# A change to a kernel

A Trainium2 kernel in Tile for eight cores. Each change is traced through the code before it is run; then its result is given, and at the end why.

## The inputs

From the reference program:

~~~python
kernel_name = 'mk_recurrent_d1_jaxref_r4_7b965c'
~~~

The reference program's inputs, by name, type and shape, before any split over the cores:

~~~text
L0_attn_x: bfloat16 [4, 1024, 256]
L0_attn_time_mix_k: bfloat16 [256]
L0_attn_time_mix_v: bfloat16 [256]
L0_attn_time_mix_r: bfloat16 [256]
L0_attn_time_decay: bfloat16 [256]
L0_attn_time_first: bfloat16 [256]
L0_attn_Wk: bfloat16 [256, 256]
L0_attn_Wv: bfloat16 [256, 256]
L0_attn_Wr: bfloat16 [256, 256]
L0_attn_Wo: bfloat16 [256, 256]
L0_attn_ln_w: bfloat16 [256]
L0_attn_ln_b: bfloat16 [256]
L0_ffn_router_weight: bfloat16 [8, 256]
L0_ffn_correction_bias: bfloat16 [8]
L0_ffn_w_gate: bfloat16 [8, 256, 128]
L0_ffn_w_up: bfloat16 [8, 256, 128]
L0_ffn_w_down: bfloat16 [8, 128, 256]
L0_ffn_sw_gate: bfloat16 [256, 128]
L0_ffn_sw_up: bfloat16 [256, 128]
L0_ffn_sw_down: bfloat16 [128, 256]
~~~

## The kernel

This version passes the check below.

~~~python
import contextlib
import concourse.bass as bass
from concourse import mybir
from concourse.libnrt import PhysicalAddress, get_dma_mask_from_physical, logical_to_physical_core_id
from concourse.masks import make_identity
F32 = mybir.dt.float32
BF = mybir.dt.bfloat16
ALU = mybir.AluOpType
AF = mybir.ActivationFunctionType
AX = mybir.AxisListType
ET = mybir.EngineType
EPS = 1e-5
def input_shard_spec():
    return {"L0_attn_x": (("core_a", "core_b"), "hbm", None)}
def route(arm, rank, engines):
    lg = arm.logical - arm.logical % 8 + rank
    pd = logical_to_physical_core_id(lg, arm.node_id_4, trn_type="TRN2")
    pa = PhysicalAddress.from_phys(pd, node_id=arm.node_id_4)
    free = get_dma_mask_from_physical(int(arm) % 128, pd)
    mine = [e for e in range(16) if free >> e & 1][:engines]
    assert len(mine) == engines
    return dict(pid=pa.pnc, routing_id=pa.rid, dma_engine_mask=sum(1 << e for e in mine))
def kernel(tc, ins, outs):
    nc = tc.nc
    with contextlib.ExitStack() as st:
        body(tc, nc, ins, outs[0], st)
def body(tc, nc, ins, out, st):
    V, S, P, T, Y = nc.vector, nc.scalar, nc.gpsimd, nc.tensor, nc.sync
    NE = 8
    x = ins["L0_attn_x"][:, :, :].flatten_outer_dims()
    cp = st.enter_context(tc.sbuf_pool(name="const", bufs=1))
    wk = st.enter_context(tc.sbuf_pool(name="work", bufs=4))
    pt = st.enter_context(tc.psum_pool(name="pt", bufs=2))
    pm = st.enter_context(tc.psum_pool(name="pm", bufs=4))
    pf = st.enter_context(tc.psum_pool(name="pf", bufs=2))
    dp = st.enter_context(tc.tile_pool(name="dram", bufs=1, space=bass.MemoryType.DRAM))
    st.enter_context(tc.manual_schedule(engines={ET.PE, ET.Activation, ET.DVE, ET.Pool, ET.SP}))
    def sb(shape, name, dt=F32):
        return cp.tile(shape, dt, name=name)
    stp = sb([128, 2], "stp")
    hal = sb([128, 2], "hal", BF)
    rec = sb([128, 8, 4, 256], "rec", BF)
    nh = sb([128, 2, 4], "nh")
    V.memset(nh[:], -0.5)
    P.memset(stp[:], 0.0)
    P.memset(hal[:], 0.0)
    cc = st.enter_context(tc.collective(replica_groups=[list(range(8))], shared_outs=[stp[:], hal[:], rec[:]], sems=6))
    wn = sb([128, 4, 2, 256], "wn", BF)
    vec = sb([128, 7, 2], "vec", BF)
    rwn = sb([8, 256], "rwn", BF)
    xt = sb([128, 4, 256], "xt", BF)
    cb = sb([128, 8], "cb", BF)
    sg, su = sb([128, 2, 128], "sg", BF), sb([128, 2, 128], "su", BF)
    wg, wu = sb([128, 8, 2, 128], "wg", BF), sb([128, 8, 2, 128], "wu", BF)
    sd, wd = sb([128, 256], "sd", BF), sb([128, 8, 256], "wd", BF)
    def ldw(i, nm):
        Y.dma_start(out=wn[:, i, :, :], in_=ins["L0_attn_" + nm][:, :].rearrange("(p k) c -> p k c", k=2))
    def ldv(i, nm):
        Y.dma_start(out=vec[:, i, :], in_=ins["L0_attn_" + nm][:].rearrange("(p k) -> p k", k=2))
    Y.dma_start(out=xt[:], in_=x.rearrange("(j p) c -> p j c", j=4))
    ldv(5, "time_decay")
    ldv(6, "time_first")
    Y.dma_start(out=rwn[:], in_=ins["L0_ffn_router_weight"][:, :])
    ldw(0, "Wk")
    ldv(0, "time_mix_k")
    ldv(1, "ln_w")
    ldv(2, "ln_b")
    Y.dma_start(out=cb[:], in_=ins["L0_ffn_correction_bias"][:].unsqueeze(0).broadcast_to([128, 8]))
    ldw(2, "Wr")
    ldv(3, "time_mix_r")
    ldw(1, "Wv")
    ldv(4, "time_mix_v")
    ldw(3, "Wo")
    junk = sb([128, 512], "junk", BF)
    V.memset(junk[:], 0.0)
    ident = sb([128, 128], "ident", BF)
    make_identity(nc, ident[:])
    ones = sb([128, 128], "ones", BF)
    P.memset(ones[:], 1.0)
    P.dma_start(out=sg[:], in_=ins["L0_ffn_sw_gate"][:, :].rearrange("(p k) i -> p k i", k=2))
    P.dma_start(out=su[:], in_=ins["L0_ffn_sw_up"][:, :].rearrange("(p k) i -> p k i", k=2))
    P.dma_start(out=wg[:], in_=ins["L0_ffn_w_gate"][:, :, :].rearrange("e (p k) i -> p e k i", k=2))
    P.dma_start(out=wu[:], in_=ins["L0_ffn_w_up"][:, :, :].rearrange("e (p k) i -> p e k i", k=2))
    P.dma_start(out=sd[:], in_=ins["L0_ffn_sw_down"][:, :])
    P.dma_start(out=wd[:], in_=ins["L0_ffn_w_down"][:, :, :].rearrange("e i h -> i e h"))
    dmy = sb([128, 1], "dmy")
    decay, first = sb([128, 2], "decay"), sb([128, 2], "first")
    S.activation(dmy[:], nh[:, 0, 0:1], AF.Exp)
    S.activation(decay[:], vec[:, 5, :], AF.Exp, scale=-1.0)
    S.activation(first[:], vec[:, 6, :], AF.Exp)
    S.activation(dmy[:], junk[:, 0:1], AF.Sqrt)
    warm = pm.tile([128, 512], F32, name="mm")
    def heat(n):
        for _ in range(n):
            T.matmul(warm[:], junk[:, 0:128], junk[:], start=True, stop=True)
    vf = sb([128, 7, 2], "vf")
    om = sb([128, 3, 2], "om")
    w1 = sb([128, 3, 2, 256], "w1", BF)
    w2 = sb([128, 3, 2, 256], "w2", BF)
    wo = sb([128, 2, 256], "wo", BF)
    def wT(i):
        ps = pt.tile([128, 2, 256], BF, name="tp")
        for k in range(2):
            for r in range(2):
                T.transpose(ps[:, k, r * 128:(r + 1) * 128], wn[:, i, r, k::2], ident[:])
        return ps
    vslot = {0: 0, 1: 4, 2: 3}
    def wev(i, ps, w, k, eng="S"):
        o, sc_ = (w1, vf[:, vslot[i], k:k + 1]) if w == 1 else (w2, om[:, i, k:k + 1])
        if eng == "S":
            S.activation(o[:, i, k, :], ps[:, k, :], AF.Identity, scale=sc_)
        else:
            V.tensor_scalar(o[:, i, k, :], ps[:, k, :], sc_, None, ALU.mult)
    def mixv(i):
        V.tensor_copy(vf[:, vslot[i], :], vec[:, vslot[i], :])
        V.tensor_scalar(om[:, i, :], vec[:, vslot[i], :], -1.0, 1.0, ALU.mult, ALU.add)
    heat(5)
    xps = pt.tile([128, 2, 512], BF, name="tp")
    for j in range(4):
        for k in range(2):
            T.transpose(xps[:, k, j * 128:(j + 1) * 128], xt[:, j, k::2], ident[:])
    rps = pf.tile([128, 2, 8], BF, name="ffn")
    for k in range(2):
        T.transpose(rps[:, k, :], rwn[:, k::2], ident[0:8, 0:8])
    kps = wT(0)
    heat(3)
    xT = sb([128, 2, 512], "xT", BF)
    S.copy(xT[:, :, 0:256], xps[:, :, 0:256])
    bst = sb([128, 4, 6], "bst")
    mv = sb([128, 4, 2], "mv")
    va = sb([128, 2, 4], "va")
    rs = sb([128, 2, 4], "rs")
    xn = sb([128, 4, 256], "xn", BF)
    xr = sb([128, 4, 256], "xr", BF)
    V.bn_stats(bst[:, 0, :], xt[:, 0, :])
    V.tensor_scalar(decay[:], decay[:], 1.0, None, ALU.add)
    V.bn_stats(bst[:, 1, :], xt[:, 1, :])
    V.bn_aggr(mv[:, 0, :], bst[:, 0, :])
    V.reciprocal(decay[:], decay[:])
    V.bn_stats(bst[:, 2, :], xt[:, 2, :])
    V.bn_aggr(mv[:, 1, :], bst[:, 1, :])
    V.bn_stats(bst[:, 3, :], xt[:, 3, :])
    V.bn_aggr(mv[:, 2, :], bst[:, 2, :])
    rwT = sb([128, 2, 8], "rwT", BF)
    V.tensor_copy(rwT[:], rps[:])
    V.bn_aggr(mv[:, 3, :], bst[:, 3, :])
    mixv(0)
    V.tensor_scalar(va[:, 0, :], mv[:, :, 1], EPS, None, ALU.add)
    V.tensor_scalar(va[:, 1, :], mv[:, :, 1], 1.0 + EPS, EPS * EPS, ALU.mult, ALU.add)
    S.activation(va[:], va[:], AF.Sqrt)
    S.activation(dmy[:], junk[:, 0:1], AF.Silu)
    V.tensor_copy(xT[:, :, 256:512], xps[:, :, 256:512])
    V.reciprocal(rs[:], va[:])
    rs1, rs2 = rs[:, 0, :], rs[:, 1, :]
    lg = pf.tile([128, 512], F32, name="ffn")
    for k in range(2):
        T.matmul(lg[:, 32:40], ones[:], rwT[:, k, :], start=(k == 0), stop=(k == 1))
    for j in range(4):
        for k in range(2):
            T.matmul(lg[:, j * 8:(j + 1) * 8], xT[:, k, j * 128:(j + 1) * 128], rwT[:, k, :], start=(k == 0), stop=(k == 1))
    rps_r = wT(2)
    rws, l1, sc, sfc = sb([128, 8], "rws"), sb([128, 4, 8], "l1"), sb([128, 4, 8], "sc"), sb([128, 4, 8], "sfc")
    l1r = sb([128, 4, 8], "l1r")
    bc_e = lambda ap: ap.unsqueeze(2).broadcast_to([128, 4, 8])
    bc_j = lambda ap: ap.unsqueeze(1).broadcast_to([128, 4, 8])
    def xr_(j):
        V.tensor_scalar(xr[:, j, :], xt[:, j, :], mv[:, j, 0:1], rs2[:, j:j + 1], ALU.subtract, ALU.mult)
    def xn_(j, eng=V):
        eng.tensor_scalar(xn[:, j, :], xt[:, j, :], mv[:, j, 0:1], rs1[:, j:j + 1], ALU.subtract, ALU.mult)
    xr_(0)
    V.tensor_copy(rws[:], lg[:, 32:40])
    xr_(1)
    V.tensor_tensor(l1[:], bc_j(rws[:]), bc_e(mv[:, 0:4, 0]), ALU.mult)
    xr_(2)
    V.tensor_tensor(l1[:], lg[:, 0:32].rearrange("p (j e) -> p j e", e=8), l1[:], ALU.subtract)
    xr_(3)
    V.scalar_tensor_tensor(l1[:], l1[:], 1e-20, bc_e(rs1[:, 0:4]), ALU.add, ALU.mult)
    S.activation(sc[:], l1[:], AF.Silu)
    xn_(3, P)
    wev(0, kps, 1, 0)
    wev(0, kps, 2, 0)
    wev(0, kps, 1, 1, "V")
    V.tensor_copy(vf[:, 1:3, :], vec[:, 1:3, :])
    V.reciprocal(l1r[:], l1[:])
    wev(0, kps, 2, 1, "V")
    aT = sb([128, 2, 512], "aT", BF)
    nT = sb([128, 2, 512], "nT", BF)
    arp = [pm.tile([128, 512], BF, name="mm") for k in range(2)]
    for j in range(4):
        for k in range(2):
            T.transpose(arp[k][:, j * 128:(j + 1) * 128], xr[:, j, k::2], ident[:])
    heat(3)
    S.activation(aT[:, 0, :], arp[0][:], AF.Identity, bias=vf[:, 2, 0:1], scale=vf[:, 1, 0:1])
    V.tensor_tensor(sc[:], sc[:], l1r[:], ALU.mult)
    V.tensor_scalar(aT[:, 1, :], arp[1][:], vf[:, 1, 1:2], vf[:, 2, 1:2], ALU.mult, ALU.add)
    hc = sb([128, 2], "hc", BF)
    S.copy(hc[:], aT[:, :, 511])
    for arm in tc.SwitchCoreId([ET.Pool], n=512):
        r = arm.logical % 8
        if r % 2 == 0:
            cc.remote_dma(hal[:], hc[:], remote_sem=cc.sems[0], **route(arm, r + 1, NE))
        else:
            cc.wait_inc(cc.sems[0], NE, acquire=[hal[:]])
    def kvr(i, ds):
        pss = [pm.tile([128, 512], F32, name="mm") for d in ds]
        for k in range(2):
            for d, ps in zip(ds, pss):
                dd = slice(d * 128, (d + 1) * 128)
                T.matmul(ps[:], w1[:, i, k, dd], aT[:, k, :], start=(k == 0), stop=False, skip_group_check=True)
                T.matmul(ps[:, 1:512], w2[:, i, k, dd], aT[:, k, 0:511], start=False, stop=False, skip_group_check=True)
        for d, ps in zip(ds, pss):
            for k in range(2):
                T.matmul(ps[:, 0:1], w2[:, i, k, d * 128:(d + 1) * 128], hal[:, k:k + 1], start=False, stop=(k == 1), skip_group_check=True)
        return pss
    vps = wT(1)
    K0, K1 = kvr(0, [0, 1])
    hi, sm = sb([128, 8, 2], "hi"), sb([128, 8, 2], "sm")
    gs, g2, gm = sb([128, 8], "gs"), sb([128, 8], "g2"), sb([128, 4, 2], "gm")
    mk, m8, mr = sb([128, 4, 8], "mk"), sb([128, 4, 8], "m8"), sb([128, 4, 8], "mr")
    e0, dn, comb = sb([128, 4, 8], "e0"), sb([128, 4], "dn"), sb([128, 4, 8], "comb", BF)
    V.tensor_tensor(sfc[:], sc[:], bc_j(cb[:]), ALU.add)
    xn_(0)
    s4 = sfc[:].rearrange("p j (g q t) -> p (j g) q t", g=2, q=2)
    V.tensor_tensor(hi[:], s4[:, :, :, 0], s4[:, :, :, 1], ALU.max)
    V.tensor_tensor(sm[:], s4[:, :, :, 0], s4[:, :, :, 1], ALU.add)
    xn_(1)
    V.tensor_tensor(gs[:], hi[:, :, 0], hi[:, :, 1], ALU.add)
    V.tensor_tensor(g2[:], sm[:, :, 0], sm[:, :, 1], ALU.max)
    xn_(2)
    V.tensor_tensor(gs[:], gs[:], g2[:], ALU.max)
    mixv(2)
    gsv = gs[:].rearrange("p (j g) -> p j g", g=2)
    V.tensor_tensor(gm[:, :, 0], gsv[:, :, 0], gsv[:, :, 1], ALU.is_ge)
    V.tensor_tensor(gm[:, :, 1], gsv[:, :, 0], gsv[:, :, 1], ALU.is_lt)
    wev(2, rps_r, 1, 0, "V")
    nps = pf.tile([128, 2, 512], BF, name="ffn")
    for j in range(4):
        for k in range(2):
            T.transpose(nps[:, k, j * 128:(j + 1) * 128], xn[:, j, k::2], ident[:])
    V.tensor_tensor(mk[:].rearrange("p j (g q) -> p (j g) q", g=2), sfc[:].rearrange("p j (g q) -> p (j g) q", g=2),
                    gm[:].rearrange("p j g -> p (j g)").unsqueeze(2).broadcast_to([128, 8, 4]), ALU.mult)
    wev(2, rps_r, 1, 1, "V")
    for j in range(4):
        V.max(m8[:, j, :], mk[:, j, :])
    wev(2, rps_r, 2, 0, "V")
    V.memset(m8[:, :, 2:8], 1e30)
    wev(2, rps_r, 2, 1, "V")
    for j in range(4):
        V.match_replace(out=mr[:, j, :], in_to_replace=m8[:, j, :], in_values=mk[:, j, :], imm_value=-1e30)
    mixv(1)
    V.scalar_tensor_tensor(e0[:], mr[:], -1e30, sc[:], ALU.is_equal, ALU.mult)
    wev(1, vps, 1, 0, "V")
    V.tensor_reduce(dn[:], e0[:], AX.X, ALU.add)
    V.tensor_copy(nT[:, 0, :], nps[:, 0, :])
    V.tensor_scalar(dn[:], dn[:], 1e-20, None, ALU.add)
    V.tensor_copy(nT[:, 1, :], nps[:, 1, :])
    V.reciprocal(dn[:], dn[:])
    wev(1, vps, 1, 1, "V")
    V.tensor_tensor(comb[:], e0[:], bc_e(dn[:]), ALU.mult)
    Kb, Kf = sb([128, 2, 512], "Kb", BF), sb([128, 2, 512], "Kf", BF)
    Sl = sb([128, 2, 512], "Sl")
    se = sb([128, 2], "se")
    S.activation(Kf[:, 0, :], K0[:], AF.Identity, scale=first[:, 0:1])
    S.activation(Kf[:, 1, :], K1[:], AF.Identity, scale=first[:, 1:2])
    def scan(o, d, init):
        V.tensor_tensor_scan(o, decay[:, d:d + 1].broadcast_to([128, 512]), Kf[:, d, :], init, ALU.mult, ALU.add)
    wev(1, vps, 2, 0, "V")
    scan(Sl[:, 0, :], 0, 0.0)
    cps = pf.tile([8, 512], BF, name="ffn")
    for j in range(4):
        T.transpose(cps[:, j * 128:(j + 1) * 128], comb[:, j, :], ident[:])
    cT = sb([8, 512], "cT", BF)
    S.copy(cT[:], cps[:])
    wev(1, vps, 2, 1)
    S.copy(Kb[:, 0, :], K0[:])
    S.copy(Kb[:, 1, :], K1[:])
    cd = dp.tile([4, 8, 128], BF, name="cd")
    Y.dma_start(out=cd[:].rearrange("j e t -> e j t"), in_=cT[:].rearrange("e (j t) -> e j t", j=4))
    cB = sb([128, 4, 8, 128], "cB", BF)
    for j in range(4):
        Y.dma_start(out=cB[:, j, :, :], in_=cd[j:j + 1, :, :].broadcast_to([128, 8, 128]))
    scan(Sl[:, 1, :], 1, 0.0)
    V.tensor_copy(se[:], Sl[:, :, 511])
    for arm in tc.SwitchCoreId([ET.Pool], n=512):
        r = arm.logical % 8
        if r % 2 == 0:
            cc.remote_dma(stp[:], se[:], remote_sem=cc.sems[1], **route(arm, r + 1, NE))
        else:
            cc.wait_inc(cc.sems[1], NE, acquire=[stp[:]])
    hhs = {}
    def gu(j, u):
        tsl = slice(j * 128, (j + 1) * 128)
        es = [8] if u == 2 else range(4 * u, 4 * u + 4)
        n = len(es)
        gp = pm.tile([128, 4, 128], F32, name="mm")
        up = pm.tile([128, 4, 128], F32, name="mm")
        for dst, w, ws in ((gp, wg, sg), (up, wu, su)):
            for q, e in enumerate(es):
                for k in range(2):
                    lw = ws[:, k, :] if e == 8 else w[:, e, k, :]
                    T.matmul(dst[:, q, :], lw, nT[:, k, tsl], start=(k == 0), stop=(k == 1))
        a = wk.tile([128, 4, 128], BF, name="a")
        S.activation(a[:, 0:n, :], gp[:, 0:n, :], AF.Silu)
        hh = wk.tile([128, 4, 128], BF, name="hh" if u < 2 else "hs")
        hhs[j, u] = hh
        return lambda: V.tensor_tensor(hh[:, 0:n, :], a[:, 0:n, :], up[:, 0:n, :], ALU.mult)
    def cmul(j, u, eng):
        hcb = wk.tile([128, 4, 128], BF, name="hcb")
        eng.tensor_tensor(hcb[:], hhs[j, u][:], cB[:, j, 4 * u:4 * u + 4, :], ALU.mult)
        hhs[j, u] = hcb
    ffns = {}
    def down(j):
        ffns[j] = pf.tile([128, 256], F32, name="ffn")
        for e in [8] + list(range(8)):
            hh = hhs[j, 2] if e == 8 else hhs[j, e // 4]
            T.matmul(ffns[j][:], hh[:, 0 if e == 8 else e % 4, :], sd[:] if e == 8 else wd[:, e, :], start=e == 8, stop=e == 7)
    Rb, RV = sb([128, 2, 512], "Rb", BF), sb([128, 2, 512], "RV", BF)
    S2, zz = sb([128, 2, 512], "S2", BF), sb([128, 2, 512], "zz", BF)
    def zfin(d):
        scan(S2[:, d, :], d, stp[:, d:d + 1])
        V.tensor_tensor(zz[:, d, :], S2[:, d, :], Kb[:, d, :], ALU.add)
        V.tensor_tensor(zz[:, d, :], zz[:, d, :], RV[:, d, :], ALU.mult)
    ss = {}
    def ymat(j):
        y = pt.tile([128, 256], F32, name="tp")
        for d in range(2):
            T.matmul(y[:], zz[:, d, j * 128:(j + 1) * 128], wo[:, d, :], start=(d == 0), stop=(d == 1))
        s = wk.tile([128, 256], BF, name="s")
        V.tensor_tensor(s[:], y[:], xn[:, j, :], ALU.add)
        ss[j] = s
    def fin(j):
        g = wk.tile([128, 256], BF, name="g")
        S.activation(g[:], ffns[j][:], AF.Silu)
        V.tensor_tensor(ss[j][:], ss[j][:], g[:], ALU.mult)
        V.tensor_tensor(rec[:, 0, j, :], ss[j][:], xt[:, j, :], ALU.add)
    def send(j):
        for arm in tc.SwitchCoreId([ET.Pool], n=512):
            r = arm.logical % 8
            if r:
                cc.remote_dma(rec[:, r, j, :], rec[:, 0, j, :], remote_sem=cc.sems[2 + j], **route(arm, 0, NE))
            else:
                cc.wait_inc(cc.sems[2 + j], 7 * NE, acquire=[rec[:, 1:8, j, :]])
    ov = out[:, :, :].flatten_outer_dims().rearrange("(r j p) c -> p r j c", r=8, j=4)
    def store(j):
        Y.dma_start(out=ov[:, :, j, :], in_=rec[:, :, j, :], cond=(pid_s == 0))
    pid_s = nc.sync.partition_id()
    R0, R1 = kvr(2, [0, 1])
    ops = pt.tile([128, 2, 256], BF, name="tp")
    for r in range(2):
        for k in range(2):
            T.transpose(ops[:, r, k * 128:(k + 1) * 128], wn[:, 3, k, r::2], ident[:])
    for d, ps in enumerate((R0, R1)):
        S.activation(Rb[:, d, :], ps[:], AF.Tanh, scale=0.5)
    S.mul(wo[:].rearrange("d r (p k) -> d r k p", k=2), ops[:].rearrange("d r (k p) -> d r k p", k=2), 0.5)
    gu(0, 0)()
    V0, V1 = kvr(1, [0, 1])
    for d, ps in enumerate((V0, V1)):
        V.scalar_tensor_tensor(RV[:, d, :], Rb[:, d, :], 1.0, ps[:], ALU.add, ALU.mult)
    gu(0, 1)()
    gu(0, 2)()
    zfin(0)
    gu(1, 0)()
    zfin(1)
    cmul(0, 0, P)
    cmul(0, 1, P)
    gu(1, 1)()
    gu(1, 2)()
    cmul(1, 0, P)
    cmul(1, 1, P)
    for j in range(4):
        down(j)
        ymat(j)
        if j + 2 < 4:
            for u in range(3):
                gu(j + 2, u)()
            cmul(j + 2, 0, P)
            cmul(j + 2, 1, P)
        fin(j)
        send(j)
        store(j)
~~~

## The check

Each version is built for the chip and then run in the instruction-level simulator with its race detector on. The run must end, and the outputs must be finite and agree with the reference within bounds. A version can fail by a data race, a semaphore race, a deadlock, NaN or inf, wrong values, a read of memory that it has not written, or a refusal by the build. The simulator fills memory that was never written with NaN and refuses most reads of bytes that still belong to an earlier tile. Tile gives a tile its slot at its first write; tiles of one tag take their slots in the order in which the code first writes them, while other ready work may be reordered; a deadlock over slots is found when the kernel is built. The race detector takes semaphore waits and drains, with what follows from them, as order. Queue order serves between TensorE's matmuls and transposes, except in the row-tile case below; on another engine it does not order a compute instruction's write after an earlier compute instruction's read, whatever the distance. It also counts as data races, when nothing orders them, two engines on one PSUM bank and 32-partition quadrant, reads included; two matmuls from different row tiles of one tiling mode into one bank and quadrant; and two Pool instructions in which different Q7 cores both read or both write the same 16 partitions, the cores being counted from each operand's start partition. A wait on an engine's compute instruction covers its earlier compute instructions. Most reads of SBUF or PSUM bytes last written under another tensor's name are refused, padding included.

## Change 1, to the kernel above

~~~diff
--- before.py
+++ after.py
@@ -29,7 +29,7 @@
     NE = 8
     x = ins["L0_attn_x"][:, :, :].flatten_outer_dims()
     cp = st.enter_context(tc.sbuf_pool(name="const", bufs=1))
-    wk = st.enter_context(tc.sbuf_pool(name="work", bufs=4))
+    wk = st.enter_context(tc.sbuf_pool(name="work", bufs=8))
     pt = st.enter_context(tc.psum_pool(name="pt", bufs=2))
     pm = st.enter_context(tc.psum_pool(name="pm", bufs=4))
     pf = st.enter_context(tc.psum_pool(name="pf", bufs=2))
@@ -40,36 +40,37 @@
     stp = sb([128, 2], "stp")
     hal = sb([128, 2], "hal", BF)
     rec = sb([128, 8, 4, 256], "rec", BF)
-    nh = sb([128, 2, 4], "nh")
-    V.memset(nh[:], -0.5)
     P.memset(stp[:], 0.0)
     P.memset(hal[:], 0.0)
     cc = st.enter_context(tc.collective(replica_groups=[list(range(8))], shared_outs=[stp[:], hal[:], rec[:]], sems=6))
-    wn = sb([128, 4, 2, 256], "wn", BF)
+    wn = [sb([128, 2, 256], f"wn{i}", BF) for i in range(4)]
     vec = sb([128, 7, 2], "vec", BF)
     rwn = sb([8, 256], "rwn", BF)
-    xt = sb([128, 4, 256], "xt", BF)
+    xt = [sb([128, 2, 256], f"xt{h}", BF) for h in range(2)]
+    xj = lambda j: xt[j // 2][:, j % 2, :]
     cb = sb([128, 8], "cb", BF)
     sg, su = sb([128, 2, 128], "sg", BF), sb([128, 2, 128], "su", BF)
     wg, wu = sb([128, 8, 2, 128], "wg", BF), sb([128, 8, 2, 128], "wu", BF)
     sd, wd = sb([128, 256], "sd", BF), sb([128, 8, 256], "wd", BF)
     def ldw(i, nm):
-        Y.dma_start(out=wn[:, i, :, :], in_=ins["L0_attn_" + nm][:, :].rearrange("(p k) c -> p k c", k=2))
+        Y.dma_start(out=wn[i][:], in_=ins["L0_attn_" + nm][:, :].rearrange("(p k) c -> p k c", k=2))
     def ldv(i, nm):
         Y.dma_start(out=vec[:, i, :], in_=ins["L0_attn_" + nm][:].rearrange("(p k) -> p k", k=2))
-    Y.dma_start(out=xt[:], in_=x.rearrange("(j p) c -> p j c", j=4))
-    ldv(5, "time_decay")
-    ldv(6, "time_first")
+    xv = x.rearrange("(h j p) c -> h p j c", h=2, j=2)
+    for h in range(2):
+        Y.dma_start(out=xt[h][:], in_=xv[h])
     Y.dma_start(out=rwn[:], in_=ins["L0_ffn_router_weight"][:, :])
     ldw(0, "Wk")
     ldv(0, "time_mix_k")
     ldv(1, "ln_w")
     ldv(2, "ln_b")
-    Y.dma_start(out=cb[:], in_=ins["L0_ffn_correction_bias"][:].unsqueeze(0).broadcast_to([128, 8]))
     ldw(2, "Wr")
     ldv(3, "time_mix_r")
     ldw(1, "Wv")
+    Y.dma_start(out=cb[:], in_=ins["L0_ffn_correction_bias"][:].unsqueeze(0).broadcast_to([128, 8]))
     ldv(4, "time_mix_v")
+    ldv(5, "time_decay")
+    ldv(6, "time_first")
     ldw(3, "Wo")
     junk = sb([128, 512], "junk", BF)
     V.memset(junk[:], 0.0)
@@ -77,216 +78,148 @@
     make_identity(nc, ident[:])
     ones = sb([128, 128], "ones", BF)
     P.memset(ones[:], 1.0)
+    P.dma_start(out=wg[:], in_=ins["L0_ffn_w_gate"][:, :, :].rearrange("e (p k) i -> p e k i", k=2))
+    P.dma_start(out=wu[:], in_=ins["L0_ffn_w_up"][:, :, :].rearrange("e (p k) i -> p e k i", k=2))
     P.dma_start(out=sg[:], in_=ins["L0_ffn_sw_gate"][:, :].rearrange("(p k) i -> p k i", k=2))
     P.dma_start(out=su[:], in_=ins["L0_ffn_sw_up"][:, :].rearrange("(p k) i -> p k i", k=2))
-    P.dma_start(out=wg[:], in_=ins["L0_ffn_w_gate"][:, :, :].rearrange("e (p k) i -> p e k i", k=2))
-    P.dma_start(out=wu[:], in_=ins["L0_ffn_w_up"][:, :, :].rearrange("e (p k) i -> p e k i", k=2))
     P.dma_start(out=sd[:], in_=ins["L0_ffn_sw_down"][:, :])
-    P.dma_start(out=wd[:], in_=ins["L0_ffn_w_down"][:, :, :].rearrange("e i h -> i e h"))
+    even = nc.vector.partition_id() % 2 == 0
     dmy = sb([128, 1], "dmy")
-    decay, first = sb([128, 2], "decay"), sb([128, 2], "first")
-    S.activation(dmy[:], nh[:, 0, 0:1], AF.Exp)
-    S.activation(decay[:], vec[:, 5, :], AF.Exp, scale=-1.0)
-    S.activation(first[:], vec[:, 6, :], AF.Exp)
     S.activation(dmy[:], junk[:, 0:1], AF.Sqrt)
     warm = pm.tile([128, 512], F32, name="mm")
     def heat(n):
         for _ in range(n):
             T.matmul(warm[:], junk[:, 0:128], junk[:], start=True, stop=True)
-    vf = sb([128, 7, 2], "vf")
-    om = sb([128, 3, 2], "om")
-    w1 = sb([128, 3, 2, 256], "w1", BF)
-    w2 = sb([128, 3, 2, 256], "w2", BF)
+    vf = sb([128, 2, 2], "vf")
+    mx = [sb([128, 2, 2], f"mx{i}") for i in range(3)]
+    ww = [sb([128, 2, 2, 256], f"ww{i}", BF) for i in range(3)]
     wo = sb([128, 2, 256], "wo", BF)
     def wT(i):
         ps = pt.tile([128, 2, 256], BF, name="tp")
         for k in range(2):
             for r in range(2):
-                T.transpose(ps[:, k, r * 128:(r + 1) * 128], wn[:, i, r, k::2], ident[:])
+                T.transpose(ps[:, k, r * 128:(r + 1) * 128], wn[i][:, r, k::2], ident[:])
         return ps
     vslot = {0: 0, 1: 4, 2: 3}
-    def wev(i, ps, w, k, eng="S"):
-        o, sc_ = (w1, vf[:, vslot[i], k:k + 1]) if w == 1 else (w2, om[:, i, k:k + 1])
+    def wev(i, ps, ks, eng):
+        for k in ks:
+            for w in range(2):
+                o, sc_ = ww[i][:, w, k, :], mx[i][:, w, k:k + 1]
+                if eng == "S":
+                    S.activation(o, ps[:, k, :], AF.Identity, scale=sc_)
+                else:
+                    V.tensor_scalar(o, ps[:, k, :], sc_, None, ALU.mult)
+    def mixv(i, eng):
         if eng == "S":
-            S.activation(o[:, i, k, :], ps[:, k, :], AF.Identity, scale=sc_)
+            S.copy(mx[i][:, 0, :], vec[:, vslot[i], :])
+            S.activation(mx[i][:, 1, :], vec[:, vslot[i], :], AF.Identity, scale=-1.0, bias=1.0)
         else:
-            V.tensor_scalar(o[:, i, k, :], ps[:, k, :], sc_, None, ALU.mult)
-    def mixv(i):
-        V.tensor_copy(vf[:, vslot[i], :], vec[:, vslot[i], :])
-        V.tensor_scalar(om[:, i, :], vec[:, vslot[i], :], -1.0, 1.0, ALU.mult, ALU.add)
-    heat(5)
-    xps = pt.tile([128, 2, 512], BF, name="tp")
-    for j in range(4):
-        for k in range(2):
-            T.transpose(xps[:, k, j * 128:(j + 1) * 128], xt[:, j, k::2], ident[:])
-    rps = pf.tile([128, 2, 8], BF, name="ffn")
-    for k in range(2):
-        T.transpose(rps[:, k, :], rwn[:, k::2], ident[0:8, 0:8])
-    kps = wT(0)
-    heat(3)
-    xT = sb([128, 2, 512], "xT", BF)
-    S.copy(xT[:, :, 0:256], xps[:, :, 0:256])
+            V.tensor_copy(mx[i][:, 0, :], vec[:, vslot[i], :])
+            V.tensor_scalar(mx[i][:, 1, :], vec[:, vslot[i], :], -1.0, 1.0, ALU.mult, ALU.add)
     bst = sb([128, 4, 6], "bst")
     mv = sb([128, 4, 2], "mv")
     va = sb([128, 2, 4], "va")
     rs = sb([128, 2, 4], "rs")
     xn = sb([128, 4, 256], "xn", BF)
     xr = sb([128, 4, 256], "xr", BF)
-    V.bn_stats(bst[:, 0, :], xt[:, 0, :])
-    V.tensor_scalar(decay[:], decay[:], 1.0, None, ALU.add)
-    V.bn_stats(bst[:, 1, :], xt[:, 1, :])
-    V.bn_aggr(mv[:, 0, :], bst[:, 0, :])
-    V.reciprocal(decay[:], decay[:])
-    V.bn_stats(bst[:, 2, :], xt[:, 2, :])
-    V.bn_aggr(mv[:, 1, :], bst[:, 1, :])
-    V.bn_stats(bst[:, 3, :], xt[:, 3, :])
-    V.bn_aggr(mv[:, 2, :], bst[:, 2, :])
+    xT = sb([128, 2, 512], "xT", BF)
     rwT = sb([128, 2, 8], "rwT", BF)
+    heat(5)
+    xps = pt.tile([128, 2, 512], BF, name="tp")
+    for h in range(2):
+        for j in (2 * h, 2 * h + 1):
+            for k in range(2):
+                T.transpose(xps[:, k, j * 128:(j + 1) * 128], xj(j)[:, k::2], ident[:])
+        S.copy(xT[:, :, h * 256:(h + 1) * 256], xps[:, :, h * 256:(h + 1) * 256])
+    rps = pf.tile([128, 2, 8], BF, name="ffn")
+    for k in range(2):
+        T.transpose(rps[:, k, :], rwn[:, k::2], ident[0:8, 0:8])
+    for j in range(4):
+        V.bn_stats(bst[:, j, :], xj(j))
+        if j:
+            V.bn_aggr(mv[:, j - 1, :], bst[:, j - 1, :])
     V.tensor_copy(rwT[:], rps[:])
     V.bn_aggr(mv[:, 3, :], bst[:, 3, :])
-    mixv(0)
     V.tensor_scalar(va[:, 0, :], mv[:, :, 1], EPS, None, ALU.add)
     V.tensor_scalar(va[:, 1, :], mv[:, :, 1], 1.0 + EPS, EPS * EPS, ALU.mult, ALU.add)
     S.activation(va[:], va[:], AF.Sqrt)
     S.activation(dmy[:], junk[:, 0:1], AF.Silu)
-    V.tensor_copy(xT[:, :, 256:512], xps[:, :, 256:512])
-    V.reciprocal(rs[:], va[:])
-    rs1, rs2 = rs[:, 0, :], rs[:, 1, :]
-    lg = pf.tile([128, 512], F32, name="ffn")
+    lg = pf.tile([128, 5, 8], F32, name="ffn")
     for k in range(2):
-        T.matmul(lg[:, 32:40], ones[:], rwT[:, k, :], start=(k == 0), stop=(k == 1))
+        T.matmul(lg[:, 4, :], ones[:], rwT[:, k, :], start=(k == 0), stop=(k == 1))
     for j in range(4):
         for k in range(2):
-            T.matmul(lg[:, j * 8:(j + 1) * 8], xT[:, k, j * 128:(j + 1) * 128], rwT[:, k, :], start=(k == 0), stop=(k == 1))
-    rps_r = wT(2)
+            T.matmul(lg[:, j, :], xT[:, k, j * 128:(j + 1) * 128], rwT[:, k, :], start=(k == 0), stop=(k == 1))
+    wps = wT(0)
     rws, l1, sc, sfc = sb([128, 8], "rws"), sb([128, 4, 8], "l1"), sb([128, 4, 8], "sc"), sb([128, 4, 8], "sfc")
     l1r = sb([128, 4, 8], "l1r")
     bc_e = lambda ap: ap.unsqueeze(2).broadcast_to([128, 4, 8])
     bc_j = lambda ap: ap.unsqueeze(1).broadcast_to([128, 4, 8])
     def xr_(j):
-        V.tensor_scalar(xr[:, j, :], xt[:, j, :], mv[:, j, 0:1], rs2[:, j:j + 1], ALU.subtract, ALU.mult)
-    def xn_(j, eng=V):
-        eng.tensor_scalar(xn[:, j, :], xt[:, j, :], mv[:, j, 0:1], rs1[:, j:j + 1], ALU.subtract, ALU.mult)
+        V.tensor_scalar(xr[:, j, :], xj(j), mv[:, j, 0:1], rs2[:, j:j + 1], ALU.subtract, ALU.mult)
+    def xn_(j):
+        V.tensor_scalar(xn[:, j, :], xj(j), mv[:, j, 0:1], rs1[:, j:j + 1], ALU.subtract, ALU.mult)
+    V.reciprocal(rs[:], va[:])
+    rs1, rs2 = rs[:, 0, :], rs[:, 1, :]
+    V.tensor_copy(rws[:], lg[:, 4, :])
     xr_(0)
-    V.tensor_copy(rws[:], lg[:, 32:40])
+    V.tensor_tensor(l1[:], bc_j(rws[:]), bc_e(mv[:, :, 0]), ALU.mult)
     xr_(1)
-    V.tensor_tensor(l1[:], bc_j(rws[:]), bc_e(mv[:, 0:4, 0]), ALU.mult)
+    V.tensor_tensor(l1[:], lg[:, 0:4, :], l1[:], ALU.subtract)
     xr_(2)
-    V.tensor_tensor(l1[:], lg[:, 0:32].rearrange("p (j e) -> p j e", e=8), l1[:], ALU.subtract)
+    V.scalar_tensor_tensor(l1[:], l1[:], 1e-20, bc_e(rs1), ALU.add, ALU.mult)
     xr_(3)
-    V.scalar_tensor_tensor(l1[:], l1[:], 1e-20, bc_e(rs1[:, 0:4]), ALU.add, ALU.mult)
+    mixv(0, "S")
+    wev(0, wps, [0], "S")
     S.activation(sc[:], l1[:], AF.Silu)
-    xn_(3, P)
-    wev(0, kps, 1, 0)
-    wev(0, kps, 2, 0)
-    wev(0, kps, 1, 1, "V")
-    V.tensor_copy(vf[:, 1:3, :], vec[:, 1:3, :])
-    V.reciprocal(l1r[:], l1[:])
-    wev(0, kps, 2, 1, "V")
+    wev(0, wps, [1], "S")
+    V.tensor_copy(vf[:], vec[:, 1:3, :])
+    xn_(0)
+    heat(2)
     aT = sb([128, 2, 512], "aT", BF)
     nT = sb([128, 2, 512], "nT", BF)
     arp = [pm.tile([128, 512], BF, name="mm") for k in range(2)]
     for j in range(4):
         for k in range(2):
             T.transpose(arp[k][:, j * 128:(j + 1) * 128], xr[:, j, k::2], ident[:])
-    heat(3)
-    S.activation(aT[:, 0, :], arp[0][:], AF.Identity, bias=vf[:, 2, 0:1], scale=vf[:, 1, 0:1])
-    V.tensor_tensor(sc[:], sc[:], l1r[:], ALU.mult)
-    V.tensor_scalar(aT[:, 1, :], arp[1][:], vf[:, 1, 1:2], vf[:, 2, 1:2], ALU.mult, ALU.add)
+    rps_r = wT(2)
+    for k in range(2):
+        V.tensor_scalar(aT[:, k, :], arp[k][:], vf[:, 0, k:k + 1], vf[:, 1, k:k + 1], ALU.mult, ALU.add)
     hc = sb([128, 2], "hc", BF)
-    S.copy(hc[:], aT[:, :, 511])
+    V.tensor_copy(hc[:], aT[:, :, 511])
+    V.reciprocal(l1r[:], l1[:])
     for arm in tc.SwitchCoreId([ET.Pool], n=512):
         r = arm.logical % 8
         if r % 2 == 0:
             cc.remote_dma(hal[:], hc[:], remote_sem=cc.sems[0], **route(arm, r + 1, NE))
         else:
             cc.wait_inc(cc.sems[0], NE, acquire=[hal[:]])
-    def kvr(i, ds):
-        pss = [pm.tile([128, 512], F32, name="mm") for d in ds]
-        for k in range(2):
-            for d, ps in zip(ds, pss):
+    P.dma_start(out=wd[:], in_=ins["L0_ffn_w_down"][:, :, :].rearrange("e i h -> i e h"))
+    mixv(2, "S")
+    wev(2, rps_r, [0, 1], "S")
+    decay, first = sb([128, 2], "decay"), sb([128, 2], "first")
+    tv, sl, sln = sb([128, 2, 2], "tv"), sb([128, 2, 2], "sl"), sb([128, 2, 2], "sln")
+    def kvr_main(i, pss, ks):
+        for k in ks:
+            for d, ps in enumerate(pss):
                 dd = slice(d * 128, (d + 1) * 128)
-                T.matmul(ps[:], w1[:, i, k, dd], aT[:, k, :], start=(k == 0), stop=False, skip_group_check=True)
-                T.matmul(ps[:, 1:512], w2[:, i, k, dd], aT[:, k, 0:511], start=False, stop=False, skip_group_check=True)
-        for d, ps in zip(ds, pss):
+                T.matmul(ps[:], ww[i][:, 0, k, dd], aT[:, k, :], start=(k == 0), stop=False, skip_group_check=True)
+                T.matmul(ps[:, 1:512], ww[i][:, 1, k, dd], aT[:, k, 0:511], start=False, stop=False, skip_group_check=True)
+    def kvr_halo(i, pss):
+        for d, ps in enumerate(pss):
             for k in range(2):
-                T.matmul(ps[:, 0:1], w2[:, i, k, d * 128:(d + 1) * 128], hal[:, k:k + 1], start=False, stop=(k == 1), skip_group_check=True)
-        return pss
+                T.matmul(ps[:, 0:1], ww[i][:, 1, k, d * 128:(d + 1) * 128], hal[:, k:k + 1], start=False, stop=(k == 1), skip_group_check=True)
+    Kp = [pm.tile([128, 512], F32, name="mm") for d in range(2)]
+    kvr_main(0, Kp, [0, 1])
     vps = wT(1)
-    K0, K1 = kvr(0, [0, 1])
-    hi, sm = sb([128, 8, 2], "hi"), sb([128, 8, 2], "sm")
-    gs, g2, gm = sb([128, 8], "gs"), sb([128, 8], "g2"), sb([128, 4, 2], "gm")
-    mk, m8, mr = sb([128, 4, 8], "mk"), sb([128, 4, 8], "m8"), sb([128, 4, 8], "mr")
-    e0, dn, comb = sb([128, 4, 8], "e0"), sb([128, 4], "dn"), sb([128, 4, 8], "comb", BF)
-    V.tensor_tensor(sfc[:], sc[:], bc_j(cb[:]), ALU.add)
-    xn_(0)
-    s4 = sfc[:].rearrange("p j (g q t) -> p (j g) q t", g=2, q=2)
-    V.tensor_tensor(hi[:], s4[:, :, :, 0], s4[:, :, :, 1], ALU.max)
-    V.tensor_tensor(sm[:], s4[:, :, :, 0], s4[:, :, :, 1], ALU.add)
-    xn_(1)
-    V.tensor_tensor(gs[:], hi[:, :, 0], hi[:, :, 1], ALU.add)
-    V.tensor_tensor(g2[:], sm[:, :, 0], sm[:, :, 1], ALU.max)
-    xn_(2)
-    V.tensor_tensor(gs[:], gs[:], g2[:], ALU.max)
-    mixv(2)
-    gsv = gs[:].rearrange("p (j g) -> p j g", g=2)
-    V.tensor_tensor(gm[:, :, 0], gsv[:, :, 0], gsv[:, :, 1], ALU.is_ge)
-    V.tensor_tensor(gm[:, :, 1], gsv[:, :, 0], gsv[:, :, 1], ALU.is_lt)
-    wev(2, rps_r, 1, 0, "V")
     nps = pf.tile([128, 2, 512], BF, name="ffn")
-    for j in range(4):
-        for k in range(2):
+    for k in range(2):
+        for j in range(4):
             T.transpose(nps[:, k, j * 128:(j + 1) * 128], xn[:, j, k::2], ident[:])
-    V.tensor_tensor(mk[:].rearrange("p j (g q) -> p (j g) q", g=2), sfc[:].rearrange("p j (g q) -> p (j g) q", g=2),
-                    gm[:].rearrange("p j g -> p (j g)").unsqueeze(2).broadcast_to([128, 8, 4]), ALU.mult)
-    wev(2, rps_r, 1, 1, "V")
-    for j in range(4):
-        V.max(m8[:, j, :], mk[:, j, :])
-    wev(2, rps_r, 2, 0, "V")
-    V.memset(m8[:, :, 2:8], 1e30)
-    wev(2, rps_r, 2, 1, "V")
-    for j in range(4):
-        V.match_replace(out=mr[:, j, :], in_to_replace=m8[:, j, :], in_values=mk[:, j, :], imm_value=-1e30)
-    mixv(1)
-    V.scalar_tensor_tensor(e0[:], mr[:], -1e30, sc[:], ALU.is_equal, ALU.mult)
-    wev(1, vps, 1, 0, "V")
-    V.tensor_reduce(dn[:], e0[:], AX.X, ALU.add)
-    V.tensor_copy(nT[:, 0, :], nps[:, 0, :])
-    V.tensor_scalar(dn[:], dn[:], 1e-20, None, ALU.add)
-    V.tensor_copy(nT[:, 1, :], nps[:, 1, :])
-    V.reciprocal(dn[:], dn[:])
-    wev(1, vps, 1, 1, "V")
-    V.tensor_tensor(comb[:], e0[:], bc_e(dn[:]), ALU.mult)
-    Kb, Kf = sb([128, 2, 512], "Kb", BF), sb([128, 2, 512], "Kf", BF)
-    Sl = sb([128, 2, 512], "Sl")
-    se = sb([128, 2], "se")
-    S.activation(Kf[:, 0, :], K0[:], AF.Identity, scale=first[:, 0:1])
-    S.activation(Kf[:, 1, :], K1[:], AF.Identity, scale=first[:, 1:2])
-    def scan(o, d, init):
-        V.tensor_tensor_scan(o, decay[:, d:d + 1].broadcast_to([128, 512]), Kf[:, d, :], init, ALU.mult, ALU.add)
-    wev(1, vps, 2, 0, "V")
-    scan(Sl[:, 0, :], 0, 0.0)
-    cps = pf.tile([8, 512], BF, name="ffn")
-    for j in range(4):
-        T.transpose(cps[:, j * 128:(j + 1) * 128], comb[:, j, :], ident[:])
-    cT = sb([8, 512], "cT", BF)
-    S.copy(cT[:], cps[:])
-    wev(1, vps, 2, 1)
-    S.copy(Kb[:, 0, :], K0[:])
-    S.copy(Kb[:, 1, :], K1[:])
-    cd = dp.tile([4, 8, 128], BF, name="cd")
-    Y.dma_start(out=cd[:].rearrange("j e t -> e j t"), in_=cT[:].rearrange("e (j t) -> e j t", j=4))
-    cB = sb([128, 4, 8, 128], "cB", BF)
-    for j in range(4):
-        Y.dma_start(out=cB[:, j, :, :], in_=cd[j:j + 1, :, :].broadcast_to([128, 8, 128]))
-    scan(Sl[:, 1, :], 1, 0.0)
-    V.tensor_copy(se[:], Sl[:, :, 511])
-    for arm in tc.SwitchCoreId([ET.Pool], n=512):
-        r = arm.logical % 8
-        if r % 2 == 0:
-            cc.remote_dma(stp[:], se[:], remote_sem=cc.sems[1], **route(arm, r + 1, NE))
-        else:
-            cc.wait_inc(cc.sems[1], NE, acquire=[stp[:]])
+    kvr_halo(0, Kp)
+    Rp = [pm.tile([128, 512], F32, name="mm") for d in range(2)]
+    kvr_main(2, Rp, [0, 1])
+    kvr_halo(2, Rp)
     hhs = {}
     def gu(j, u):
         tsl = slice(j * 128, (j + 1) * 128)
@@ -315,10 +248,111 @@
             hh = hhs[j, 2] if e == 8 else hhs[j, e // 4]
             T.matmul(ffns[j][:], hh[:, 0 if e == 8 else e % 4, :], sd[:] if e == 8 else wd[:, e, :], start=e == 8, stop=e == 7)
     Rb, RV = sb([128, 2, 512], "Rb", BF), sb([128, 2, 512], "RV", BF)
-    S2, zz = sb([128, 2, 512], "S2", BF), sb([128, 2, 512], "zz", BF)
-    def zfin(d):
-        scan(S2[:, d, :], d, stp[:, d:d + 1])
-        V.tensor_tensor(zz[:, d, :], S2[:, d, :], Kb[:, d, :], ALU.add)
+    SS, zz = sb([128, 2, 512], "SS", BF), sb([128, 2, 512], "zz", BF)
+    hi, sm = sb([128, 8, 2], "hi"), sb([128, 8, 2], "sm")
+    gs, g2, gm = sb([128, 8], "gs"), sb([128, 8], "g2"), sb([128, 4, 2], "gm")
+    mk, m8, mr = sb([128, 4, 8], "mk"), sb([128, 4, 8], "m8"), sb([128, 4, 8], "mr")
+    e0, dn, comb = sb([128, 4, 8], "e0"), sb([128, 4], "dn"), sb([128, 4, 8], "comb", BF)
+    V.tensor_tensor(sc[:], sc[:], l1r[:], ALU.mult)
+    xn_(1)
+    V.tensor_tensor(sfc[:], sc[:], bc_j(cb[:]), ALU.add)
+    s4 = sfc[:].rearrange("p j (g q t) -> p (j g) q t", g=2, q=2)
+    xn_(2)
+    V.tensor_tensor(hi[:], s4[:, :, :, 0], s4[:, :, :, 1], ALU.max)
+    V.tensor_tensor(sm[:], s4[:, :, :, 0], s4[:, :, :, 1], ALU.add)
+    xn_(3)
+    V.tensor_tensor(gs[:], hi[:, :, 0], hi[:, :, 1], ALU.add)
+    V.tensor_tensor(g2[:], sm[:, :, 0], sm[:, :, 1], ALU.max)
+    mixv(1, "V")
+    V.tensor_tensor(gs[:], gs[:], g2[:], ALU.max)
+    gsv = gs[:].rearrange("p (j g) -> p j g", g=2)
+    V.tensor_scalar(tv[:], vec[:, 5:7, :], 1e-20, None, ALU.add)
+    V.tensor_tensor(gm[:, :, 0], gsv[:, :, 0], gsv[:, :, 1], ALU.is_ge)
+    V.tensor_tensor(gm[:, :, 1], gsv[:, :, 0], gsv[:, :, 1], ALU.is_lt)
+    S.activation(sl[:], tv[:], AF.Silu)
+    S.activation(sln[:], tv[:], AF.Silu, scale=-1.0)
+    wev(1, vps, [0], "V")
+    V.tensor_tensor(mk[:].rearrange("p j (g q) -> p (j g) q", g=2), sfc[:].rearrange("p j (g q) -> p (j g) q", g=2),
+                    gm[:].rearrange("p j g -> p (j g)").unsqueeze(2).broadcast_to([128, 8, 4]), ALU.mult)
+    V.tensor_copy(nT[:, 0, :], nps[:, 0, :])
+    for j in range(4):
+        V.max(m8[:, j, :], mk[:, j, :])
+    V.tensor_copy(nT[:, 1, :], nps[:, 1, :])
+    V.memset(m8[:, :, 2:8], 1e30)
+    V.reciprocal(decay[:], tv[:, 0, :])
+    V.reciprocal(first[:], sln[:, 1, :])
+    for j in range(4):
+        V.match_replace(out=mr[:, j, :], in_to_replace=m8[:, j, :], in_values=mk[:, j, :], imm_value=-1e30)
+    V.tensor_tensor(decay[:], sl[:, 0, :], decay[:], ALU.mult)
+    V.scalar_tensor_tensor(first[:], sl[:, 1, :], -1.0, first[:], ALU.mult, ALU.mult)
+    Kb, Kf = sb([128, 2, 512], "Kb", BF), sb([128, 2, 512], "Kf", BF)
+    for d in range(2):
+        S.activation(Kf[:, d, :], Kp[d][:], AF.Identity, scale=first[:, d:d + 1])
+        S.copy(Kb[:, d, :], Kp[d][:])
+    for d in range(2):
+        S.activation(Rb[:, d, :], Rp[d][:], AF.Tanh, scale=0.5)
+    V.scalar_tensor_tensor(e0[:], mr[:], -1e30, sc[:], ALU.is_equal, ALU.mult)
+    wev(1, vps, [1], "V")
+    V.tensor_reduce(dn[:], e0[:], AX.X, ALU.add)
+    V.tensor_scalar(dn[:], dn[:], 1e-20, None, ALU.add)
+    V.reciprocal(dn[:], dn[:])
+    V.tensor_tensor(comb[:], e0[:], bc_e(dn[:]), ALU.mult)
+    hh00 = gu(0, 0)
+    hh01 = gu(0, 1)
+    cps = pt.tile([8, 512], BF, name="tp")
+    for j in range(4):
+        T.transpose(cps[:, j * 128:(j + 1) * 128], comb[:, j, :], ident[:])
+    cT = sb([8, 512], "cT", BF)
+    S.copy(cT[:], cps[:])
+    cd = dp.tile([4, 8, 128], BF, name="cd")
+    Y.dma_start(out=cd[:].rearrange("j e t -> e j t"), in_=cT[:].rearrange("e (j t) -> e j t", j=4))
+    cB = sb([128, 4, 8, 128], "cB", BF)
+    for j in range(4):
+        Y.dma_start(out=cB[:, j, :, :], in_=cd[j:j + 1, :, :].broadcast_to([128, 8, 128]))
+    Vp = [pf.tile([128, 512], F32, name="ffn") for d in range(2)]
+    kvr_main(1, Vp, [0, 1])
+    kvr_halo(1, Vp)
+    hh02 = gu(0, 2)
+    se = sb([128, 2], "se")
+    def scan(d, init):
+        V.tensor_tensor_scan(SS[:, d, :], decay[:, d:d + 1].broadcast_to([128, 512]), Kf[:, d, :], init, ALU.mult, ALU.add)
+    with tc.If(even):
+        scan(0, 0.0)
+    hh00()
+    hh01()
+    with tc.If(even):
+        scan(1, 0.0)
+        V.tensor_copy(se[:], SS[:, :, 511])
+    for arm in tc.SwitchCoreId([ET.Pool], n=512):
+        r = arm.logical % 8
+        if r % 2 == 0:
+            cc.remote_dma(stp[:], se[:], remote_sem=cc.sems[1], **route(arm, r + 1, NE))
+        else:
+            cc.wait_inc(cc.sems[1], NE, acquire=[stp[:]])
+    hh02()
+    hh10 = gu(1, 0)
+    for d in range(2):
+        V.scalar_tensor_tensor(RV[:, d, :], Rb[:, d, :], 1.0, Vp[d][:], ALU.add, ALU.mult)
+    ops = pt.tile([128, 2, 256], BF, name="tp")
+    for r in range(2):
+        for k in range(2):
+            T.transpose(ops[:, r, k * 128:(k + 1) * 128], wn[3][:, k, r::2], ident[:])
+    S.mul(wo[:].rearrange("d r (p k) -> d r k p", k=2), ops[:].rearrange("d r (k p) -> d r k p", k=2), 0.5)
+    hh10()
+    gu(1, 1)()
+    gu(1, 2)()
+    with tc.If(even == 0):
+        for d in range(2):
+            scan(d, stp[:, d:d + 1])
+    cmul(0, 0, P)
+    cmul(0, 1, P)
+    cmul(1, 0, P)
+    cmul(1, 1, P)
+    for u in range(3):
+        gu(2, u)()
+    for d in range(2):
+        V.tensor_tensor(zz[:, d, :], SS[:, d, :], Kb[:, d, :], ALU.add)
+    for d in range(2):
         V.tensor_tensor(zz[:, d, :], zz[:, d, :], RV[:, d, :], ALU.mult)
     ss = {}
     def ymat(j):
@@ -332,7 +366,7 @@
         g = wk.tile([128, 256], BF, name="g")
         S.activation(g[:], ffns[j][:], AF.Silu)
         V.tensor_tensor(ss[j][:], ss[j][:], g[:], ALU.mult)
-        V.tensor_tensor(rec[:, 0, j, :], ss[j][:], xt[:, j, :], ALU.add)
+        V.tensor_tensor(rec[:, 0, j, :], ss[j][:], xj(j), ALU.add)
     def send(j):
         for arm in tc.SwitchCoreId([ET.Pool], n=512):
             r = arm.logical % 8
@@ -341,40 +375,28 @@
             else:
                 cc.wait_inc(cc.sems[2 + j], 7 * NE, acquire=[rec[:, 1:8, j, :]])
     ov = out[:, :, :].flatten_outer_dims().rearrange("(r j p) c -> p r j c", r=8, j=4)
+    pid_s = nc.sync.partition_id()
     def store(j):
         Y.dma_start(out=ov[:, :, j, :], in_=rec[:, :, j, :], cond=(pid_s == 0))
-    pid_s = nc.sync.partition_id()
-    R0, R1 = kvr(2, [0, 1])
-    ops = pt.tile([128, 2, 256], BF, name="tp")
-    for r in range(2):
-        for k in range(2):
-            T.transpose(ops[:, r, k * 128:(k + 1) * 128], wn[:, 3, k, r::2], ident[:])
-    for d, ps in enumerate((R0, R1)):
-        S.activation(Rb[:, d, :], ps[:], AF.Tanh, scale=0.5)
-    S.mul(wo[:].rearrange("d r (p k) -> d r k p", k=2), ops[:].rearrange("d r (k p) -> d r k p", k=2), 0.5)
-    gu(0, 0)()
-    V0, V1 = kvr(1, [0, 1])
-    for d, ps in enumerate((V0, V1)):
-        V.scalar_tensor_tensor(RV[:, d, :], Rb[:, d, :], 1.0, ps[:], ALU.add, ALU.mult)
-    gu(0, 1)()
-    gu(0, 2)()
-    zfin(0)
-    gu(1, 0)()
-    zfin(1)
-    cmul(0, 0, P)
-    cmul(0, 1, P)
-    gu(1, 1)()
-    gu(1, 2)()
-    cmul(1, 0, P)
-    cmul(1, 1, P)
-    for j in range(4):
-        down(j)
-        ymat(j)
-        if j + 2 < 4:
-            for u in range(3):
-                gu(j + 2, u)()
-            cmul(j + 2, 0, P)
-            cmul(j + 2, 1, P)
+    def tail(j):
         fin(j)
         send(j)
         store(j)
+    down(0)
+    ymat(0)
+    cmul(2, 0, P)
+    cmul(2, 1, P)
+    tail(0)
+    for u in range(3):
+        gu(3, u)()
+    down(1)
+    ymat(1)
+    cmul(3, 0, V)
+    cmul(3, 1, V)
+    tail(1)
+    ymat(2)
+    down(2)
+    tail(2)
+    ymat(3)
+    down(3)
+    tail(3)
~~~

### Trace

1. Hunks, in diff order.
   - `wk` bufs go from 4 to 8 (tags a, hh, hs, hcb, s, g).
   - `nh` and its memset go. `wn` becomes four tiles and `xt` two tiles of [128,2,256], read through `xj`. The loads are reordered.
   - Pool loads are reordered, and the `wd` load moves after the first core switch.
   - `even` is a new Vector register condition. The Exp activations go.
   - `vf`, `om`, `w1`, `w2` become `vf` [128,2,2], `mx[i]`, `ww[i]`. `mixv` gains an engine argument.
   - The front is reordered: `xps` is evacuated in halves, `lg` is [128,5,8], Pool's `xn_` moves to Vector, and `aT` and `hc` are made on Vector.
   - `kvr` splits into `kvr_main` and `kvr_halo`. The tiles are `Kp`, `Rp` (pm) and `Vp` (pf), and `cps` moves to pt.
   - `decay` and `first` come from Silu ratios.
   - `Sl` and `S2` merge into `SS` (BF), written under `tc.If(even)` or `tc.If(even == 0)`.
   - The tail is unrolled by hand, with `cmul(3, …, V)`.

2. Input layout. `"(h j p) c -> h p j c", h=2, j=2` puts token (2h+j)·128+p at partition p of `xt[h]`. For j=3, `xj(3)` is `xt[1][:, 1, :]`, rows 384..511, as before. Each `wn[i]` is written whole by one DMA and read as `wn[i][:, r, k::2]`, including `wn[3][:, k, r::2]` for `ops`. No reader of the old names or of `nh` remains.

3. Coefficients. `vf[:] = vec[:, 1:3, :]`, so index 0 is `ln_w` and index 1 is `ln_b`. `aT` uses `vf[:, 0, k]` as multiplier and `vf[:, 1, k]` as addend, matching the former slots 1 and 2. `mx[i][:, 0]` is the mix and `mx[i][:, 1]` is one minus it. `vslot` still maps 0, 1, 2 to 0, 4, 3. `mixv(0,"S")` and `mixv(2,"S")` precede their `wev` on Scalar, and `mixv(1,"V")` precedes `wev(1, vps, …, "V")`. The Trainium skill (ScalarE page) gives ACTIVATE as func(scale·in+bias) with immediates or pointers, so `scale=-1.0, bias=1.0` is a legal form.

4. Does the Silu form reproduce decay and first? With t = td + 1e-20, `sl` = t·σ(t), and `decay` = sl·(1/t) = σ(td), which equals the old 1/(1+exp(−td)). For first, `sln` = −t·σ(−t) and `first` = −sl/sln = σ(t)/σ(−t) = exp(t). At td = 0, t = 1e-20, sl is about 5e-21, the reciprocal is 1e20 and the quotient is 0.5. `first` is 5e-21 · 2e20 = 1. `tv` is F32, so neither 1e-20 nor its reciprocal leaves the range. `first` reads `sl`, `sln` and its own reciprocal, all written earlier. No NaN here.

5. Space. `wk` at 8 slots is 8·(4·1 KiB + 2·0.5 KiB) = 40 KiB per partition. The largest constants are `rec` 16 KiB, `cB` 8 KiB, and `wg`, `wu`, `wd` 4 KiB each. The total is far below 208 KiB. PSUM is 2+4+2 = 8 banks, and every tile is at most 2 KiB.

6. pt slots (tp): xps 0, wps 1, rps_r 0, vps 1, cps 0, ops 1, y0 0, y1 1, y2 0, y3 1. rps_r waits for the second `S.copy(xT…)`, before which Scalar needs nothing from rps_r. vps waits for `wev(0)` on Scalar. cps waits for `wev(2)`. ops waits for `wev(1, vps, [1], "V")`, which precedes `comb`. y0 waits for the cT copy, and y2 for Vector's add in `ymat(0)`. No cycle.

7. pf slots (ffn): rps 0, lg 1, nps 0, Vp0 1, Vp1 0, ffns0 1, ffns1 0, ffns2 1, ffns3 0. nps waits for the rwT copy, Vp0 for lg's reads into `rws` and `l1`, and Vp1 for the `nT` copies. ffns0 waits for the `RV` instructions, which stand before `hh10()` on Vector and need only Vp and Rb. ffns2 waits for `fin(0)`'s Silu, which `tail(0)` issues earlier.

8. pm slots (mm): warm 0, arp 1 and 2, Kp 3 and 0, Rp 1 and 2, then g00 3, u00 0, g01 1, u01 2, and g02, u02, g10, u10 in slots that these free. Could the delayed products deadlock? At worst u02 waits for `hh00()`, which on Vector follows `comb` and the first If. Those need Kf and Scalar's Silu of g00, all fed by matmuls issued before gu(0,2). u10 at worst waits for `hh01()`, also before `hh02()`. Vector's next product, `hh02()`, needs gu(0,2), which is now free to run. g00 waits on Kf0 and Kb0, which wait for `first`; that is built before `e0`. No cycle closes.

9. wk slots. hh is written 8 times, hcb 8, hs 4, s and g 4 each, and a 12 times. Only a reuses slots: the ninth a waits for the first's product, issued long before. `hhs[j,u]` is replaced only by `cmul`, and `down(j)` follows that. `cmul(2)` stands after `ymat(0)` and before `down(2)`, and `cmul(3)` before `down(3)`.

10. Accumulation. Each Kp bank gets `start=True` on k=0 over all 512 columns. Shifted adds on 1:512 follow, and later `kvr_halo` adds at column 0. Intervening transposes write vps and nps, other banks, so their clearing of has_written stays there. lg's groups are opened and finished one after another in disjoint columns; a later start clears bits, not data, and no earlier group resumes.

11. Bank conflicts. The h=1 transposes write xps while Scalar may read its h=0 half: one bank. The accesses are to one tile, and the tile framework serializes any two engines on one bank within a tensor, so the later transposes wait for the copy. Kp is read only by Scalar, and Vp only by Vector.

12. Conditional scans. Even cores run `scan(0, 0.0)`, `scan(1, 0.0)` and then `se`; odd cores run both scans with `stp`. Exactly one path writes each half of SS before `zz` reads it. Even cores formerly scanned with stp = 0, so their result is the same. `se` is unwritten on odd cores, yet only `r % 2 == 0` reads it. Odd `stp` comes after `cc.wait_inc(cc.sems[1], NE, acquire=[stp[:]])`.

13. Is an odd core's Kf ordered when the first If, and any wait inside it, is skipped? `hh00()` lies outside the If and waits on Scalar's Silu for gu(0,0), issued after all Kf and Kb writes. A wait on an engine's compute instruction covers its earlier compute instructions, so the later scan is ordered. A wait on Vector's later work on odd cores depends on the framework balancing counts across a skipped branch. That is its own job, with all semaphores generated by it. `even == 0` compares a condition with zero; the printed lines do not show how that expression lowers.

14. Precision. `se` now passes through BF (a relative 2^-9 on the initial state), then decays through the scan. SS is rounded to BF anyway, as S2 was. This looks comparable with existing rounding.

15. Cross-core order. hal: even cores send after `hc`, and odd Pool waits before issuing the `wd` load. `wd` is first read in `down(0)`, ordered by its DMA. Semaphores 0..5 keep counts NE and 7·NE. The even sender's `se` needs no odd-core data, so no cross-core cycle.

16. Weighing. Slots, banks, layouts and algebra all close. The riskiest new access is the odd core's read of Kf and `stp` in the conditional scan, closed by `hh00()`'s wait outside the If and by the acquire on `stp`. Residual doubt is the lowering of the Vector-only If and of `even == 0`, and the BF carry. The forecast is a pass.

Verdict before the run: it passes the check (chance of passing: 76 in 100).

### Result

The version produced NaN or inf.

~~~text
concourse.bass_interp.WorkerFailure: Worker process crashed during simulation: 1 (exit code 1), 2 (exit code 1), 3 (exit code 1), 4 (exit code 1), 5 (exit code 1), 6 (exit code 1), 7 (exit code 1), 8 (exit code 1)
Worker 1 raised bass_rust.NonfiniteError: ffn_821 has 49152 nan elements, 75%
(The other workers' errors are in this exception's `raised`, and on stderr.)
~~~

## Trying a fix

Worker 1's message counts 49152 NaN elements, 75%, in a tile tagged `ffn`. `V.tensor_copy(nT[:, 0, :], nps[:, 0, :])` reads 128·512 = 65536 elements of `nps`, and 49152 is 128·384, three of its four 128-column blocks. The change writes the transposes into `nps`, which read `xn[:, j, k::2]` for all four j, when only `xn_(0)` stands above them. `xn_(1)`, `xn_(2)` and `xn_(3)` come further down. Dependencies follow code order, so these transposes read memory never written, and the later writes merely wait for those reads. A repair must put all four writes above the transposes. Hoisting three calls does this and leaves the TensorE order, with `nps` before `kvr_halo(0, Kp)`, as the change set it. No other printed read stands above its first write.

~~~diff
--- before.py
+++ after.py
@@ -213,4 +213,6 @@
     kvr_main(0, Kp, [0, 1])
     vps = wT(1)
+    for j in range(1, 4):
+        xn_(j)
     nps = pf.tile([128, 2, 512], BF, name="ffn")
     for k in range(2):
@@ -255,11 +257,8 @@
     e0, dn, comb = sb([128, 4, 8], "e0"), sb([128, 4], "dn"), sb([128, 4, 8], "comb", BF)
     V.tensor_tensor(sc[:], sc[:], l1r[:], ALU.mult)
-    xn_(1)
     V.tensor_tensor(sfc[:], sc[:], bc_j(cb[:]), ALU.add)
     s4 = sfc[:].rearrange("p j (g q t) -> p (j g) q t", g=2, q=2)
-    xn_(2)
     V.tensor_tensor(hi[:], s4[:, :, :, 0], s4[:, :, :, 1], ALU.max)
     V.tensor_tensor(sm[:], s4[:, :, :, 0], s4[:, :, :, 1], ALU.add)
-    xn_(3)
     V.tensor_tensor(gs[:], hi[:, :, 0], hi[:, :, 1], ALU.add)
     V.tensor_tensor(g2[:], sm[:, :, 0], sm[:, :, 1], ALU.max)
~~~

Each `xn_` needs only `xt`, `mv` and `rs`, all written earlier, so the hoisted calls close no cycle, and every block of `nps` becomes a transpose of written data. Slots, space and counts stay as they were. What remains is what the NaN may have hidden: the conditional scans with the odd cores' `stp`, the lowering of `even == 0`, and the rounding of `se` through BF. The build already accepted those forms, so a pass is likelier. Chance of passing: 82 in 100.

The patched version passed the check.

The run confirms that with all four `xn_` calls above the transposes the NaN is gone and the check passes, `tc.If(even == 0)` and the BF `se` included; the patched version was not run on a chip. It cures the fault and adds no wait beyond the true dependency. It gives up the interleaving of three `xn_` calls with the routing instructions on Vector. Moving the `nps` transposes below `xn_(3)` would keep that.

## Why change 1 failed

The deciding rule is Tile's dependency tracking: a read waits only for writes that stand above it in the code. In the passing kernel `xn_(3, P)` and `xn_(0)` to `xn_(2)` all stood above the `nps` transposes, which protected them. On a chip the harm is real, though not run: the same order would put leftover SBUF bytes into `nT`, and so into every `gu(1..3, u)`.

The trace in hindsight. Step 7 fell short: "nps waits for the rwT copy" is true of the slot of `nps`, but the step never looks at its operand `xn`. Step 10 names the same transposes again, only for their banks. Step 2 checked the renamed `xt` and `wn`, and step 1 mentioned that Pool's `xn_` moved to Vector, but no step set the four `xn_` calls against the reads.

Listing writers in code order would have shown it: `xn_(0)` after `V.tensor_copy(vf[:], vec[:, 1:3, :])`, then the `nps` transposes for j = 0 to 3, and `xn_(1)` only after `V.tensor_tensor(sc[:], sc[:], l1r[:], ALU.mult)`. Step 16's "layouts and algebra all close" leaves out the order of writes and reads, so it did not carry the forecast. Its choice of riskiest access was mistaken, and its doubts about the Vector-only If, `even == 0` and the BF carry brought no failure in the patched version.

Step 15 is also false, without bearing on this failure, where it says that "odd Pool waits before issuing the `wd` load": by default `cc.wait_inc` only announces the coming count and holds no engine, and later reads and writes of `hal` on that core, such as the matmuls of `kvr_halo`, wait for it. The banks and the 40 KiB of step 5 hold.

To carry over. When a change reorders instructions under Tile, go to each reader in code order and find above it the writer of every part of the tile that it reads; a read traced before its write gets no wait for it.
